# A change to a kernel

A Trainium2 kernel in Tile for eight cores. Each change is traced through the code before it is run; then its result is given, and at the end why.

## The inputs

From the reference program:

~~~python
kernel_name = 'mk_seq_postln_d1_jaxref_r8_cdbf9e'
_drawn_inputs = setup_float32
def setup_float32(seed: int=0):
    np.random.seed(seed)
    _w = jnp.asarray
    def _L0_attn_setup():
        import jax, jax.numpy as jnp
        import numpy as np
        N_HEADS = 16
        HEAD_DIM = 64
        DIM = 128
        BATCH = 2
        SEQ = 256
        key = jax.random.key(0)
        ks = jax.random.split(key, 6)
        hd = N_HEADS * HEAD_DIM
        scale_in = 1.0 / np.sqrt(DIM)
        scale_out = 1.0 / np.sqrt(hd)
        return {'x': jax.random.normal(ks[0], (BATCH, SEQ, DIM), dtype=jnp.float32), 'Wq': jax.random.normal(ks[1], (DIM, hd), dtype=jnp.float32) * scale_in, 'Wk': jax.random.normal(ks[2], (DIM, hd), dtype=jnp.float32) * scale_in, 'Wv': jax.random.normal(ks[3], (DIM, hd), dtype=jnp.float32) * scale_in, 'Wo': jax.random.normal(ks[4], (hd, DIM), dtype=jnp.float32) * scale_out, 'bo': jnp.zeros((DIM,), dtype=jnp.float32)}
    _L0_attn_in = _L0_attn_setup()
    def _L0_ffn_setup():
        import jax, jax.numpy as jnp
        import numpy as np
        TOP_K = 2
        key = jax.random.key(0)
        k1, k2, k3, k4 = jax.random.split(key, 4)
        B, S, H, F, E = (2, 256, 128, 352, 8)
        hidden_states = jax.random.normal(k1, (B, S, H), dtype=jnp.float32)
        wqkv = jax.random.normal(k2, (3 * E, H), dtype=jnp.float32) * 0.02
        w1 = jax.random.normal(k3, (E, 2 * F, H), dtype=jnp.float32) * 0.02
        w2 = jax.random.normal(k4, (E, H, F), dtype=jnp.float32) * 0.02
        return {'hidden_states': hidden_states, 'wqkv': wqkv, 'w1': w1, 'w2': w2}
    _L0_ffn_in = _L0_ffn_setup()
    _d = {'L0_attn_x': _L0_attn_in['x'], 'L0_attn_Wq': _L0_attn_in['Wq'], 'L0_attn_Wk': _L0_attn_in['Wk'], 'L0_attn_Wv': _L0_attn_in['Wv'], 'L0_attn_Wo': _L0_attn_in['Wo'], 'L0_attn_bo': _L0_attn_in['bo'], 'L0_ffn_wqkv': _L0_ffn_in['wqkv'], 'L0_ffn_w1': _L0_ffn_in['w1'], 'L0_ffn_w2': _L0_ffn_in['w2']}
    _x0 = _d['L0_attn_x']
    _d['L0_attn_x'] = jax.random.normal(jax.random.fold_in(jax.random.key(0), 1), (2, 1024, 128), dtype=_x0.dtype)
    del _x0
    return _d
def setup_float32(seed=0):
    import zlib
    import numpy as np
    out = dict(_drawn_inputs(seed))
    spreads = {'L0_attn_bo': (0.0, 0.1)}
    factors = {'L0_ffn_wqkv': 8.0, 'L0_ffn_w1': 8.0, 'L0_ffn_w2': 8.0}
    for name, (base, spread) in spreads.items():
        noise = np.random.default_rng([zlib.crc32(name.encode()), seed]).standard_normal(out[name].shape)
        drawn = base * np.exp(spread * noise) if base else spread * noise
        out[name] = jnp.asarray(drawn.astype(out[name].dtype))
    for name, factor in factors.items():
        out[name] = (out[name] * factor).astype(out[name].dtype)
    return out
def setup_inputs():
    return {k: jnp.asarray(v).astype(jnp.bfloat16) for k, v in setup_float32(0).items()}
~~~

## The kernel

This version passes the check below. Parts that the changes do not touch are left out, as marked.

~~~python
from concourse import bass, mybir
from concourse.kernels.custom_comms.mesh import tile_mesh_allgather_device, tile_mesh_alltoall_device
from concourse.libnrt import PhysicalAddress, get_dma_mask_from_physical, logical_to_physical_core_id
F32, F16, BF16 = mybir.dt.float32, mybir.dt.float16, mybir.dt.bfloat16
ACT = mybir.ActivationFunctionType
ALU = mybir.AluOpType
AX = mybir.AxisListType.X
ENG = mybir.EngineType
def input_shard_spec():
    heads = ("core_b", "hbm")
    return {
        "L0_attn_x": ("core_a", None, None),
# ... lines 13 to 17 left out
def kernel(tc, ins, outs):
    nc = tc.nc
    x, Wq, Wk, Wv, Wo = (ins["L0_attn_" + n] for n in ("x", "Wq", "Wk", "Wv", "Wo"))
    bo, wqkv, w1, w2 = ins["L0_attn_bo"], ins["L0_ffn_wqkv"], ins["L0_ffn_w1"], ins["L0_ffn_w2"]
# ... lines 22 to 26 left out
    ):
        warm = cp.tile([1, 1], F32, name="warm")
# ... lines 29 to 43 left out
        nc.sync.dma_start(out=bo_s[:], in_=bo[:].unsqueeze(0))
# ... lines 45 to 54 left out
        nc.scalar.activation(warm[:], warm[:], ACT.Exp)
        idf = cp.tile([128, 128], F32, name="idf")
        nc.gpsimd.memset(idf[:], 0.0)
        V = cp.tile([128, 8, 4, 65], F16, name="V")
# ... lines 59 to 61 left out
        xm = []
        for i in range(2):
            t = cp.tile([128, 128], BF16, name=f"xm{i}")
            src = x[0, i * 512:(i + 1) * 512, :].rearrange("(p t) d -> t p d", t=4)
            nc.gpsimd.dma_start(out=t[:], in_=src[bass.ds(j, 1), :, :].rearrange("t p d -> (t p) d"))
            xm.append(t[:])
# ... lines 68 to 70 left out
        idh = cp.tile([128, 128], F16, name="idh")
# ... lines 72 to 78 left out
        kT = [cp.tile([128, 1024], F16, name=f"kT{h}") for h in range(2)]
        qT = [cp.tile([128, 1024], F16, name=f"qT{h}") for h in range(2)]
        wrT = cp.tile([128, 24], F32, name="wrT")
        wrc = cp.tile([128, 24], F32, name="wrc")
        wo_x = cp.tile([128, 2, 152], F16, name="wo_x")
        woT = cp.tile([128, 2, 128], F32, name="woT")
        xbT = cp.tile([128, 128], F32, name="xbT")
        boT = cp.tile([128, 1], F32, name="boT")
        mones = cp.tile([128, 128], F32, name="mones")
        nc.gpsimd.memset(mones[:], -1.0)
        send1 = [wp.tile([128, PZ[i] // 128, WID[GRP[i]]], F16, name=f"send1_{i}") for i in range(NP)]
        recv1 = [wp.tile([128, 4, WID[i]], F16, name=f"recv1_{i}") for i in range(2)]
        send2 = [wp.tile([128, 128], BF16, name=f"send2_{i}") for i in range(2)]
        recv2 = [wp.tile([128, 8, 128], BF16, name=f"recv2_{i}") for i in range(2)]
        rall = wp.tile([128, 32], F32, name="rall")
        for t in recv2:
            nc.gpsimd.memset(t[:], 0.0)
        bads = wp.tile([1, 8, 1], F32, name="bads")
# ... lines 97 to 103 stand in the diff
            exact(tc, nc, locals())
PZ = (512, 256, 256)
NP = len(PZ)
Q0 = tuple(sum(PZ[:i]) for i in range(NP))
GRP = (0, 1, 1)
WID = (128, 152)
PIECES = ((0,), (1, 2))
TOK = (slice(0, 128), slice(0, 64), slice(64, 128))
FO = (0, 128, 224)
RC = tuple(q // 32 for q in Q0)
POOL_SMALL = 0.16
# ... lines 115 to 122 stand in the diff
class Plan:
    def __init__(self):
        self.ops, self.prod, self.filler = [], {}, None
    def op(self, eng, dur, prio, fn, r=(), w=(), alloc=(), use=(), lat=None, ch=None, alts=None):
        if PRIO:
            prio = PRIO[len(self.ops)]
        if ch:
            eng, dur, uses = alts[CHOICE.get(ch, 0)]
            use = use if uses else ()
        deps = [d for k in r for d in self.prod[k]]
        i = len(self.ops)
        tiles = (*alloc, *use)
        for t in tiles:
            t.ops.append(i)
        for t in use:
            deps.append(t.ops[0])
        self.ops.append(dict(eng=eng, dur=dur, prio=prio, fn=fn, deps=sorted(set(deps) - {i}), alloc=alloc, lat=LAT[eng] if lat is None else lat, ch=ch, alts=alts))
        for k in w:
            self.prod.setdefault(k, []).append(i)
        return i
    def fill(self, t, t1, held, keep, end, order):
# ... lines 144 to 146 left out
        for k in BANKS["b"]:
            us = held[k].ops if k in held else ()
            if k not in keep and all(u in end and end[u] + self.ops[u]["lat"] <= t for u in us):
# ... lines 150 to 152 left out
                self.ops.append(dict(eng="PE", dur=0.14 * count, prio=99, fn=lambda: self.filler(h, count), deps=[], alloc=(), lat=LAT["PE"]))
                end[i] = t + 0.14 * count
                order.append((t, i))
# ... lines 156 to 160 left out
    def run(self):
        ops, end, order = self.ops, {}, []
        n = len(ops)
        free, held = {}, {}
        left, users, dep_t = [len(o["deps"]) for o in ops], [[] for _ in ops], [0.0] * n
        for i, o in enumerate(ops):
            for d in o["deps"]:
                users[d].append(i)
        ready = {i for i in range(n) if not left[i]}
        while ready:
# ... lines 171 to 175 left out
            best, cands, pick = None, [], {}
            for i in ready:
                o = ops[i]
                t = max(free.get(o["eng"], 0.0), dep_t[i])
                taken = []
                for a in o["alloc"]:
                    fits = [(banks[k], k) for k in BANKS[a.ring] if k in banks and k not in taken]
# ... lines 183 to 185 left out
                    taken.append(k)
# ... lines 187 to 192 left out
            t0, _, i = min(cands)
            eng = ops[i]["eng"]
            lim = t0 + WINDOW.get(eng, 0.0)
            _, i, t0 = min((p, q, t) for t, p, q in cands if t <= lim and ops[q]["eng"] == eng)
# ... lines 197 to 210 left out
        assert all(i in end for i in range(n))
        self.end = end
        return order
def sends(arm, parts, sem):
    base = arm.logical - arm.logical % 8
    src = arm.pa.phys
    taken, res = 0, []
    for rank, s, d, n in parts:
        dst = logical_to_physical_core_id(base + rank, arm.node_id_4, trn_type="TRN2")
# ... lines 220 to 229 left out
def exact(tc, nc, L):
    g = lambda *ns: [L[n] for n in ns]
    wp, ps, x, out, pid = g("wp", "ps", "x", "out", "pid")
    xT, wq_s, wk_s, wv_s, w1T, w2T, wo_s, bo_s, wrT = g("xT", "wq_s", "wk_s", "wv_s", "w1T", "w2T", "wo_s", "bo_s", "wrT")
    idf, idb, iota, ones, nhalf = g("idf", "idb", "iota", "ones", "nhalf")
    mm, DV, AC, PO = nc.tensor.matmul, nc.vector, nc.scalar, nc.gpsimd
    made = {}
    def sb(name, shape, dtype=F32):
        if name not in made:
            made[name] = wp.tile(list(shape), dtype, name="ex_" + name)
        return made[name]
# ... lines 241 to 243 left out
        return ps.tile(list(shape), F32, name=f"b{bank[0] % 4}")
# ... lines 245 to 250 left out
        for hp in range(2):
# ... lines 252 to 260 left out
    a, aT, p, pT, nm, rsum, rinv = (sb(n, s) for n, s in (("a", [128, 256]), ("aT", [128, 2, 128]), ("p", [128, 1024]), ("pT", [128, 512]), ("nm", [128, 1]), ("rsum", [128, 1]), ("rinv", [128, 1])))
# ... lines 262 to 300 left out
        DV.bn_stats(out=st[:], in_=src)
        DV.bn_aggr(out=mv[:], in_=st[:])
# ... lines 303 to 306 left out
    with tc.For_i(0, 256, 128) as u0:
# ... lines 308 to 326 left out
        DV.tensor_tensor(o[:], m[:, 0:8].unsqueeze(2).to_broadcast(B3), m[:, 8:16].unsqueeze(1).to_broadcast(B3), op=ALU.mult)
        DV.tensor_reduce(mx[:], o[:], op=ALU.max, axis=AX)
        DV.tensor_tensor(o[:], o[:], mx[:].unsqueeze(2).to_broadcast(B3), op=ALU.subtract)
        AC.activation(e[:], o[:], ACT.Exp)
        DV.tensor_reduce(mx[:], e[:], op=ALU.add, axis=AX)
        DV.tensor_tensor(e[:], e[:], m[:, 16:24].unsqueeze(1).to_broadcast(B3), op=ALU.mult)
        DV.tensor_reduce(l[:], e[:], op=ALU.add, axis=AX)
        DV.reciprocal(mx[:], mx[:])
        DV.tensor_tensor(l[:], l[:], mx[:], op=ALU.mult)
        DV.max(out=v8[:], in_=l[:])
        DV.max_index(out=i8[:], in_max=v8[:], in_values=l[:])
        DV.tensor_tensor(d[:, 0:1], v8[:, 0:1], v8[:, 1:2], op=ALU.subtract)
        AC.activation(d[:, 1:2], d[:, 0:1], ACT.Tanh, scale=0.5)
        DV.tensor_scalar(d[:, 2:3], d[:, 1:2], 0.5, 0.5, op0=ALU.mult, op1=ALU.add)
        DV.tensor_scalar(d[:, 3:4], d[:, 1:2], -0.5, 0.5, op0=ALU.mult, op1=ALU.add)
        DV.tensor_scalar(gt[:], iota[:], i8[:, 0:1], None, op0=ALU.is_equal)
        DV.tensor_scalar(l[:], iota[:], i8[:, 1:2], None, op0=ALU.is_equal)
        DV.tensor_scalar(gt[:], gt[:], d[:, 2:3], None, op0=ALU.mult)
        DV.scalar_tensor_tensor(gt[:], l[:], d[:, 3:4], gt[:], op0=ALU.mult, op1=ALU.add)
        for ex in range(8):
            r, th, hb = psum([128, 128]), sb("th", [128, 384]), sb("hb", [128, 384], BF16)
# ... lines 348 to 352 left out
            AC.activation(th[:], hg[:, 0, 0:384], ACT.Tanh, scale=0.5)
            DV.scalar_tensor_tensor(th[:], th[:], 1.0, hg[:, 0, 0:384], op0=ALU.add, op1=ALU.mult)
            DV.scalar_tensor_tensor(hb[:], th[:], 0.5, hg[:, 1, 0:384], op0=ALU.mult, op1=ALU.mult)
            for c in range(3):
                mm(r[:], lhsT=hb[:, c * 128:(c + 1) * 128], rhs=w2T[:, c, ex * 128:(ex + 1) * 128], start=(c == 0), stop=(c == 2))
            DV.scalar_tensor_tensor(x1[:], r[:], gt[:, ex:ex + 1], x1[:], op0=ALU.mult, op1=ALU.add)
        layernorm(x1[:], y16[:, bass.ds(u0, 128)])
    tile_mesh_allgather_device(tc, every[:], y16[:], "R p f -> S p R f", replica_groups=[list(range(8))])
    nc.sync.dma_start(out=out[:, :, :].rearrange("b (k u p) d -> p (b k) u d", k=4, u=2), in_=every[:].rearrange("p r (u d) -> p r u d", u=2))
def body(tc, nc, cc, L):
    g = lambda *ns: [L[n] for n in ns]
    cp, wp, ps = g("cp", "wp", "ps")
    warm, junk, xT, wq_s, wk_s, wv_s, w1T, w2T, wo_s, bo_s, wr_s, xm = g("warm", "junk", "xT", "wq_s", "wk_s", "wv_s", "w1T", "w2T", "wo_s", "bo_s", "wr_s", "xm")
    idf, idb, idh, ones, nhalf, iota, V, kT, qT, wrT, wrc, mones, wo_x, woT, xbT, boT = g("idf", "idb", "idh", "ones", "nhalf", "iota", "V", "kT", "qT", "wrT", "wrc", "mones", "wo_x", "woT", "xbT", "boT")
    send1, recv1, send2, recv2, rall, out = g("send1", "recv1", "send2", "recv2", "rall", "out")
    mm = nc.tensor.matmul
    DV, AC, PO = nc.vector, nc.scalar, nc.gpsimd
    P = Plan()
    cnt = [0]
    def sb(shape, dtype=F32, name="t"):
        cnt[0] += 1
        return wp.tile(list(shape), dtype, name=f"{name}_{cnt[0]}")
    def get(h):
        if h.t is None:
            h.t = ps.tile(list(h.shape), h.dtype, name=h.bank)
        return h.t
    def op(eng, dur, prio, fn, alloc=(), **kw):
        def go():
            for a in alloc:
                get(a)
            fn()
        return P.op(eng, dur, prio, go, alloc=alloc, **kw)
    dve = lambda n: (64 + n) / 960
    act = lambda n: 0.055 + n / 1200
    cost = {"DVE": dve, "ACT": act}
    def copy(eng):
        return AC.copy if eng == "ACT" else DV.tensor_copy
    pick = lambda ch: CHOICE.get(ch, 0)
# ... lines 391 to 396 stand in the diff
        h = Tl("b", [128, hi - lo])
        xs = [f"xT{c}" for c in range(lo // 512, (hi + 511) // 512)]
        def m():
            mm(h.t[:], lhsT=w[:, hp * 128:(hp + 1) * 128], rhs=xT[:, lo:hi], start=True, stop=True)
        ch = f"ev{dn}{hp}_{lo}"
        order = (eng, "ACT" if eng == "DVE" else "DVE")
        def ev():
            o, e = dst[hp][:, lo:hi], copy(order[pick(ch)])
# ... lines 405 to 410 left out
        op("PE", (hi - lo) / 1700 + 0.03, prio, m, alloc=(h,), r=[wn] + xs)
        ws = [f"{dn}{hp}_{c}" for c in range(lo // 128, hi // 128)]
        op(eng, cost[eng](hi - lo), prio, ev, use=(h,), w=ws, ch=ch, alts=[(e, cost[e](hi - lo), 1) for e in order])
    def first_q():
        o = qT[0][:, 0:512].rearrange("c (t p) -> c t p", t=4)
        for u, eng in ((0, "DVE"), (1, "ACT")):
            h = Tl("b", [128, 256])
            op("PE", 0.22, -10 + 0.1 * u, lambda u=u, h=h: mm(h.t[:], lhsT=wq_s[:, 0:128], rhs=xT[:, u * 256:u * 256 + 256], start=True, stop=True),
               alloc=(h,), r=["wq", "xT0"])
            op(eng, cost[eng](256), -10 + 0.1 * u, lambda u=u, h=h, eng=eng: copy(eng)(o[:, :, u * 64:u * 64 + 64], h.t[:].rearrange("c (p t) -> c t p", t=4)),
               use=(h,), w=[f"q0_{c}" for c in range(4)])
    def heat(prio, count, n=512):
        h = Tl("b", [128, 512])
        def go():
            for _ in range(count):
                mm(h.t[:, 0:n], lhsT=junk[:, 0:128], rhs=junk[:, 0:n], start=True, stop=True)
        op("PE", 0.43 * count * n / 512, prio, go, alloc=(h,), r=["junk"])
    heat(-20, 5)
    def filler(h, count):
        t = get(h)
        for _ in range(count):
            mm(t[:, 0:256], lhsT=junk[:, 0:128], rhs=junk[:, 0:256], start=True, stop=True)
    P.filler = filler
    def vproj(tp, prio):
# ... lines 435 to 438 left out
        op("PE", 0.3, prio, m, alloc=(h,), r=["wv", f"xT{tp // 2}"])
        cp_op(f"v{tp}", 512, prio, lambda: V[:, 2 * tp:2 * tp + 2, :, 0:64], lambda: h.t[:].rearrange("p (t h d) -> p t h d", t=2, h=4), "DVE",
# ... lines 441 to 454 left out
    def prep():
        h = Tl("b", [128, 24], BF16)
        op("PE", 0.07, 12, lambda: nc.tensor.transpose(h.t[:], wr_s[:], idb[0:24, 0:24]), alloc=(h,), r=["wr", "id"])
        op("DVE", dve(24), 12, lambda: DV.tensor_copy(wrT[:], h.t[:]), use=(h,), w=["wrT"])
        c = Tl("b", [128, 24])
        op("PE", 0.25, 13, lambda: mm(c.t[:], lhsT=mones[:], rhs=wrT[:], start=True, stop=True), alloc=(c,), r=["wrT", "id"])
        op("DVE", 0.12, 13, lambda: DV.scalar_tensor_tensor(wrc[:], c.t[:], 1.0 / 128, wrT[:], op0=ALU.mult, op1=ALU.add), use=(c,), r=["wrT"], w=["wrc"])
# ... lines 462 to 465 left out
        op("PE", 0.15, 14, tr, alloc=(t,), r=["wo", "id"])
        cp_op("woT", 256, 14, lambda: woT[:], lambda: t.t[:], "DVE", use=(t,), w=["woT"])
        op("POOL", 0.66, 14.1, lambda: PO.tensor_copy(wo_x[:, :, 0:128], wo_s[:]), r=["wo"], w=["wox"])
        m = Tl("b", [128, 2, 24])
        def comp():
            for u in range(2):
                mm(m.t[:, u, :], lhsT=woT[:, u, :], rhs=wrc[:], start=True, stop=True)
        op("PE", 0.4, 14.2, comp, alloc=(m,), r=["woT", "wrc"])
        cp_op("wox2", 48, 14.2, lambda: wo_x[:, :, 128:152], lambda: m.t[:], "DVE", use=(m,), w=["wox"])
        b = Tl("b", [128, 1])
        op("PE", 0.07, 15, lambda: mm(b.t[:], lhsT=bo_s[:], rhs=ones[:, 0:1], start=True, stop=True), alloc=(b,), r=["bo", "id"])
        op("DVE", dve(4), 15, lambda: DV.tensor_copy(boT[:], b.t[:]), use=(b,), w=["boT"])
        xt = Tl("b", [128, 128], BF16)
        op("PE", 0.1, 15.1, lambda: nc.tensor.transpose(xt.t[:], xm[1], idb[:]), alloc=(xt,), r=["xm", "id"])
        op("DVE", dve(128), 15.1, lambda: DV.tensor_scalar(xbT[:], xt.t[:], boT[:, 0:1], None, op0=ALU.add), use=(xt,), r=["boT"], w=["xbT"])
# ... lines 481 to 493 stand in the diff
                    mm(s.t[:, h, c * PZ[i]:(c + 1) * PZ[i]], lhsT=kT[hp][h * 64:(h + 1) * 64, kt * 128:(kt + 1) * 128],
# ... lines 495 to 507 stand in the diff
                op("ACT", 0.48, n + 0.1 * h, lambda h=h: exp2(h), use=(s,), w=[("p", n), ("p", n, h)])
        else:
            op("ACT", 0.905, n, exp, use=(s,), w=[("p", n)])
        if k == 0:
# ... lines 512 to 517 stand in the diff
                t = get(ts[h])[:] if PZ[i] == 512 else get(ts[0])[:, h]
                for c, kt in enumerate(kts):
                    for qs in range(nq):
                        first = kt == 0 and qs == 0 and (PZ[i] == 512 or h == 0)
                        mm(t[:, qs, :], lhsT=p[0][:, h, c * PZ[i] + qs * 128:c * PZ[i] + (qs + 1) * 128], rhs=V[:, kt, 2 * hp + h, :],
                           start=first, stop=(seen[i, hp] == 8 and c == nk - 1), skip_group_check=True)
        kw = dict(alloc=tuple(ts)) if k == 0 else dict(use=tuple(ts))
        if last:
            for h in range(2):
                op("PE", 0.16, n + 0.5 + 0.1 * h, lambda h=h: av_mm((h,)), r=[("p", n, h), ("av", i, hp)] if h == 0 else [("p", n, h), ("avh", 0)], w=[("avh", h)], **kw)
        else:
            op("PE", 0.29, n + 0.5, av_mm, r=[("p", n)] + [f"V{kt}" for kt in kts], w=[("av", i, hp)], **kw)
    def norm(i, hp, prio):
        nq = PZ[i] // 128
        if hp == 0:
            asb[i] = sb([128, 2, nq, 2, 64], F16, "asb")
        a = asb[i]
        ts = av[i, hp]
        if PZ[i] == 512:
            for h in range(2):
                c = RC[i] + (hp * 2 + h) * 4
                r = rall[:, c:c + 4]
                op("DVE", 0.09, prio, lambda h=h, r=r: DV.reciprocal(r, ts[h].t[:, :, 64]), use=(ts[h],), r=[("av", i, hp)], w=[("rc", i, hp, h), "rall"])
                op("DVE", dve(256), prio, lambda h=h, r=r: DV.tensor_tensor(a[:, hp, :, h, :], ts[h].t[:, :, 0:64], r.unsqueeze(2).to_broadcast([128, 4, 64]), op=ALU.mult),
                   use=(ts[h],), r=[("rc", i, hp, h)], w=[("a", i, hp)])
        else:
            for hs in ((0, 1),) if i < NP - 1 or hp == 0 else ((0,), (1,)):
                norm_part(i, hp, prio + 0.1 * hs[0], hs)
    def norm_part(i, hp, prio, hs):
        a, t = asb[i], av[i, hp][0]
        h0, nh = hs[0], len(hs)
        c = RC[i] + hp * 4 + 2 * h0
        r = rall[:, c:c + 2 * nh].rearrange("p (h q) -> p h q", h=nh)
        ks = [("av", i, hp)] if nh == 2 else [("avh", h0)]
        op("DVE", 0.09, prio, lambda: DV.reciprocal(r, t.t[:, h0:h0 + nh, :, 64]), use=(t,), r=ks, w=[("rc", i, hp, h0), "rall"])
        op("DVE", dve(128 * nh), prio, lambda: DV.tensor_tensor(a[:, hp, :, h0:h0 + nh, :].rearrange("p q h d -> p h q d"), t.t[:, h0:h0 + nh, :, 0:64], r.unsqueeze(3).to_broadcast([128, nh, 2, 64]), op=ALU.mult),
           use=(t,), r=[("rc", i, hp, h0)], w=[("a", i, hp)])
    def transp(i, hp, prio, eng="DVE"):
        nq = PZ[i] // 128
        h = Tl("b", [128, nq, 128], F16)
        aT[i, hp] = sb([128, nq, 128], F16, "aT")
        def tr():
            for qs in range(nq):
# ... lines 561 to 570 stand in the diff
        h = Tl("b", [128, nq, wd])
        def wo(hp):
            for qs in range(nq):
                mm(h.t[:, qs, :], lhsT=aT[i, hp][:, qs, :], rhs=wo_x[:, hp, 0:wd], start=(hp + qs == 0), stop=(hp == 1), skip_group_check=True)
        def snd():
            for arm in tc.SwitchCoreId([ENG.Pool], n=256):
                r = arm.logical % 8
                jj, b4 = r % 4, r - r % 4
                if PZ[i] == 512:
                    src = [send1[i][:, k, :] for k in range(4)]
                else:
                    src = [send1[i][(k % 2) * 64:(k % 2) * 64 + 64, k // 2, :] for k in range(4)]
                cc.remote_dma_fused(sends(arm, [(b4 + k, src[k], recv1[GRP[i]][TOK[i], jj, :], 4) for k in range(4)], cc.sems[i]))
# ... lines 584 to 591 stand in the diff
        op("DMA", 0.05, prio + 0.3, lambda: cc.wait_inc(cc.sems[i], 16, acquire=[recv1[GRP[i]][TOK[i]]]), r=[("snd", i)], w=[("rcv", i)])
    lnt = {}
    def layernorm(src, dst, tag, n, prio, r, use, w):
        st, mv, ve, rs = lnt[tag] = [sb([n, c], name="ln") for c in (6, 2, 1, 1)]
        op("DVE", dve(128), prio, lambda: DV.bn_stats(out=st[:], in_=src()), r=r, use=use, w=[(tag, 0)])
        op("DVE", 0.08, prio, lambda: DV.bn_aggr(out=mv[:], in_=st[:]), r=[(tag, 0)], w=[(tag, 1)])
        op("DVE", 0.07, prio, lambda: DV.tensor_scalar(ve[:], mv[:, 1:2], 1e-5, None, op0=ALU.add), r=[(tag, 1)], w=[(tag, 2)])
        op("POOL", 0.53, prio, lambda: PO.tensor_tensor(rs[:], ve[:], nhalf[0:n, :], op=ALU.pow), r=[(tag, 2)], w=[(tag, 3)])
        ch = "ln" + tag
        nm, nb = sb([n, 1], name="ln"), sb([n, 1], name="ln")
        def when(fn):
            return lambda: fn() if pick(ch) else None
        def apply():
            if pick(ch):
                AC.activation(dst, src(), ACT.Identity, scale=rs[:, 0:1], bias=nb[:, 0:1])
            else:
                DV.tensor_scalar(dst, src(), mv[:, 0:1], rs[:, 0:1], op0=ALU.subtract, op1=ALU.mult)
        op("POOL", 0, prio, when(lambda: PO.tensor_scalar(nm[:], mv[:, 0:1], -1.0, None, op0=ALU.mult)), r=[(tag, 1)], w=[(tag, 4)], ch=ch, alts=[("NONE", 0, 0), ("POOL", 0.18, 0)])
        op("POOL", 0, prio, when(lambda: PO.tensor_tensor(nb[:], nm[:], rs[:], op=ALU.mult)), r=[(tag, 3), (tag, 4)], w=[(tag, 5)], ch=ch, alts=[("NONE", 0, 0), ("POOL", 0.16, 0)])
        op("DVE", 0, prio, apply, r=[(tag, 5)], use=use, w=w, ch=ch, alts=[("DVE", dve(256), 1), ("ACT", 0.34, 1)])
    x1, x1T, x1Tb, gate, acc = {}, {}, {}, {}, {}
    zts = {}
    def ln1(i, prio, raw=False):
        n = 128
        wd = WID[i]
        z = Tl("b", [n, wd])
        def z0():
            mm(z.t[:, 0:128], lhsT=ones[:, 0:n], rhs=bo_s[:], start=True, stop=False, skip_group_check=True)
            mm(z.t[:, 0:128], lhsT=idb[:], rhs=xm[i], start=False, stop=False, skip_group_check=True)
            if raw:
                mm(z.t[:, 128:152], lhsT=xbT[:], rhs=wrc[:], start=False, stop=False, skip_group_check=True)
# ... lines 623 to 629 stand in the diff
            cp_op(f"m0{i}", 24, prio, lambda: m0[:], lambda: z.t[:, 128:152], "DVE", use=(z,), r=[("z", i)], w=[("m0", i)])
        x1[i] = sb([n, 128], name="x1")
        layernorm(lambda: z.t[:, 0:128], x1[i][:], f"a{i}", n, prio, [("z", i)], (z,), [("x1", i)])
        h = Tl("b", [128, n])
        x1T[i], x1Tb[i] = sb([128, n], name="x1T"), sb([128, n], BF16, name="x1Tb")
        op("PE", 0.12, prio, lambda: nc.tensor.transpose(h.t[:], x1[i][:], idf[0:n, 0:n]), alloc=(h,), r=[("x1", i), "id"])
        cp_op(f"x1Tb{i}", n, prio, lambda: x1Tb[i][:], lambda: h.t[:], "DVE", use=(h,), w=[("x1Tb", i)])
        if not raw:
            cp_op(f"x1T{i}", n, prio + 0.01, lambda: x1T[i][:], lambda: h.t[:], "DVE", use=(h,), w=[("x1T", i)])
    def router(i, prio, use_exp):
        n = 128
        h = Tl("b", [n, 24])
        T = lambda s=(n, 8, 8), d=F32: sb(s, d, "r")
        B3 = [n, 8, 8]
        K = lambda k: ("r", i, k)
        m, o, mx, e, s, ev, l, v8, d, td = T((n, 24)), T(), T((n, 8)), T(), T((n, 8)), T(), T((n, 8)), T((n, 8)), T((n, 1)), T((n, 1))
        raw = i in zts
        if not raw:
            op("PE", 0.18, prio, lambda: mm(h.t[:], lhsT=x1T[i][:], rhs=wrT[:], start=True, stop=True), alloc=(h,), r=[("x1T", i), "wrT"])
        def dv(n_, fn, r, w, pr=prio):
            op("DVE", dve(n_), pr, fn, r=[K(x) for x in r], w=[K(w)])
        if raw:
            _, mv, _, rs = lnt[f"a{i}"]
            m, v2, rq, rh = zts[i], T((n, 1)), T((n, 1)), T((n, 1))
            P.prod[K("m")] = P.prod[("m0", i)]
            op("DVE", 0.07, prio, lambda: DV.tensor_scalar(v2[:], mv[:, 1:2], 2.0, 2e-5, op0=ALU.mult, op1=ALU.add), r=[(f"a{i}", 1)], w=[K("v2")])
            op("DVE", 0.08, prio, lambda: DV.reciprocal(rq[:], v2[:]), r=[K("v2")], w=[K("rq")])
            op("POOL", POOL_SMALL, prio, lambda: PO.tensor_scalar(rh[:], rs[:], 0.5, None, op0=ALU.mult), r=[(f"a{i}", 3)], w=[K("rh")])
        else:
            op("DVE", 0.09, prio, lambda: DV.tensor_copy(m[:], h.t[:]), use=(h,), w=[K("m")])
        o2 = T()
        dv(64, lambda: DV.tensor_tensor(o[:], m[:, 0:8].unsqueeze(2).to_broadcast(B3), m[:, 8:16].unsqueeze(1).to_broadcast(B3), op=ALU.mult), ["m"], "o")
# ... lines 662 to 673 stand in the diff
            dv(64, lambda: DV.tensor_reduce(s1[:], e2[:], op=ALU.add, axis=AX), ["e2"], "s1")
            dv(8, lambda: DV.tensor_scalar(s[:], s1[:], -4.0, None, op0=ALU.add), ["s1"], "s")
        sr, l0 = T((n, 8)), T((n, 8))
        op("DVE", 0.12, prio, lambda: DV.reciprocal(sr[:], s[:]), r=[K("s")], w=[K("sr")])
        dv(64, lambda: DV.tensor_reduce(l0[:], ev[:], op=ALU.add, axis=AX), ["ev"], "l0")
# ... lines 679 to 685 stand in the diff
            c = f"r{i}{name}"
            op("POOL", 0, prio, lambda: fn((PO, DV)[pick(c)]), r=[K(x) for x in r], w=[K(name)], ch=c, alts=[("POOL", d_pool, 0), ("DVE", d_dve, 0)])
        small("a1", lambda E: E.tensor_scalar(a1[:], iota[0:n, :], i8[:, 0:1], 0.5, op0=ALU.is_equal, op1=ALU.mult), ["i8"], 0.28, 0.13)
        small("a2", lambda E: E.tensor_scalar(a2[:], iota[0:n, :], i8[:, 1:2], 0.5, op0=ALU.is_equal, op1=ALU.mult), ["i8"], 0.28, 0.13)
        small("dh", lambda E: E.tensor_tensor(dh[:], a1[:], a2[:], op=ALU.subtract), ["a1", "a2"], 0.16, 0.08)
        small("ch", lambda E: E.tensor_tensor(ch[:], a1[:], a2[:], op=ALU.add), ["a1", "a2"], 0.16, 0.08)
        gate[i] = T((n, 8))
        op("DVE", 0.15, prio, lambda: DV.scalar_tensor_tensor(gate[i][:], dh[:], td[:, 0:1], ch[:], op0=ALU.mult, op1=ALU.add),
           r=[K("td"), K("dh"), K("ch")], w=[("gate", i)])
    hsb = {}
    def ffn_slot(i, chunks, ring, prio, after=()):
        n, half = 128, 2
        groups = [chunks[q:q + half] for q in range(0, len(chunks), half)]
        h = Tl(ring, [128, len(groups), 2, 256])
        for gi, cs in enumerate(groups):
            slot_part(i, h, gi, cs, prio + 0.02 * gi, after)
    def slot_part(i, h, gi, cs, prio, after):
        n = 128
        N = n * len(cs)
        A = lambda w: h.t[:, gi, w, 0:N]
        hb = sb([128, N], BF16, "h")
        def hm():
            for w in range(2):
                for q, (e, c) in enumerate(cs):
                    o = e * 704 + w * 352 + FO[c]
                    mm(A(w)[:, q * n:(q + 1) * n], lhsT=w1T[:, 0, o:o + 128], rhs=x1Tb[i][:], start=True, stop=True)
        tag = ("f", i, cs[0])
# ... lines 713 to 729 stand in the diff
        half = 2
        ch = [(e, c) for e in range(8) for c in range(3)]
        k, q, o = 0, 0, 0
        while k < 24:
            ring = rings[q % len(rings)]
            m = min(half * (2 if ring == "s" else 1), 24 - k)
            ffn_slot(i, ch[k:k + m], ring, prio + step * k)
            k, q = k + m, q + 1
# ... lines 738 to 740 left out
        ffn_y(i, list(range(8)), prio + step * 24)
    def ffn_o(i, es, prio, on_pe=False):
        n = 128
        t = Tl("b", [n, len(es), 128])
        def om():
            for q, e in enumerate(es):
                for c in range(3):
                    mm(t.t[:, q, :], lhsT=hsb[i, (e, c)], rhs=w2T[:, c, e * 128:(e + 1) * 128], start=(c == 0), stop=(c == 2))
        op("PE", 0.067 * 3 * len(es), prio, om, alloc=(t,), r=[("h", i, e, c) for e in es for c in range(3)] + ["w2z"] + ([] if on_pe else [("gate", i)]))
        if on_pe:
            ob = sb([n, len(es), 128], BF16, "ob")
            c = f"o{i}_{es[0] // 2}"
            G = lambda: gate[i][:, es[0]:es[0] + 2].unsqueeze(2)
            def scaled(q):
                AC.activation(ob[:, q, :], t.t[:, q, :], ACT.Copy, scale=gate[i][:, es[q]:es[q] + 1])
            def first():
                if pick(c) == 0:
                    scaled(0)
                else:
                    DV.tensor_tensor(ob[:], t.t[:], G().to_broadcast([n, 2, 128]), op=ALU.mult)
            def second():
                if pick(c) == 0:
                    scaled(1)
            ws = [("ob", i, e) for e in es]
            op("ACT", 0.25, prio, first, use=(t,), r=[("gate", i)], w=ws, ch=c, alts=[("ACT", 0.25, 1), ("DVE", dve(256), 1)])
            op("ACT", 0.25, prio, second, use=(t,), r=[("gate", i)], w=ws, ch=c, alts=[("ACT", 0.25, 1), ("NONE", 0, 0)])
            for q, e in enumerate(es):
                osb[i, e] = ob[:, q, :]
            return
        for q, e in enumerate(es):
            a, ka = acc.get(i, (x1[i], ("x1", i)))
            b = sb([n, 128], name="acc")
            op("DVE", 0.27, prio, lambda q=q, e=e, a=a, b=b: DV.scalar_tensor_tensor(b[:], t.t[:, q, :], gate[i][:, e:e + 1], a[:], op0=ALU.mult, op1=ALU.add),
# ... lines 774 to 776 left out
    def ffn_y(i, es, prio):
# ... lines 778 to 780 left out
        op("PE", 0.27, prio, lambda: mm(y.t[:], lhsT=idf[:], rhs=a[:], start=True, stop=False), alloc=(y,), r=[ka, ("ob", i, es[0])])
        added = []
        def add(q):
            for u in (q, q + 1):
                added.append(u)
                mm(y.t[:], lhsT=idb[:], rhs=osb[i, es[u]], start=False, stop=(len(added) == ne))
        for q in range(0, ne, 2):
            op("PE", 0.14, prio, lambda q=q: add(q), use=(y,), r=[("ob", i, es[q]), ("ob", i, es[q + 1])], w=[("y", i)])
    def fin(i, prio):
# ... lines 790 to 795 left out
        def snd():
            for arm in tc.SwitchCoreId([ENG.Pool], n=256):
# ... lines 798 to 801 left out
        def wait():
            if i < 1:
                for arm in tc.SwitchCoreId([ENG.Pool], n=256):
# ... lines 805 to 809 left out
        op("POOL", 0.4, prio, snd, r=[("s2", i)], w=[("g", i)], lat=1.5)
        op("POOL", 0.5, prio + 0.1, wait, r=[("g", i)], w=[("gw", i)])
        op("SP", 0.6, prio + 0.2, store, r=[("gw", i)])
    def flags(prio):
        fa, fb, fn, bad = sb([128, 32], name="fl"), sb([128, 32], name="fl"), sb([128, 1], name="fl"), sb([1, 1], name="fl")
        bads, badi = g("bads", "badi")
        op("DVE", 0.1, prio, lambda: DV.tensor_scalar(fa[:], rall[:], 4.0, None, op0=ALU.is_le), r=["rall"], w=["fa"])
        op("DVE", 0.15, prio, lambda: DV.scalar_tensor_tensor(fb[:], rall[:], 1.0 / 60000.0, fa[:], op0=ALU.is_ge, op1=ALU.mult, accum_out=fn[:]), r=["fa"], w=["fn"])
        h = Tl("b", [1, 1])
        op("PE", 0.07, prio, lambda: mm(h.t[:], lhsT=fn[:], rhs=mones[:, 0:1], start=True, stop=True), alloc=(h,), r=["fn"])
        op("DVE", 0.07, prio, lambda: DV.tensor_scalar(bad[:], h.t[:], BAD_ABOVE, None, op0=ALU.is_gt), use=(h,), w=["bad"])
        sem = cc.sems[NP + 2]
        op("POOL", 1.0, prio, lambda: cc.remote_dma_broadcast_einops(bads[:], bad[:], remote_sem=sem, repeat="R p f -> S p R f"), r=["bad", ("snd", NP - 1)], w=["bads"], lat=2.0)
        op("DMA", 0.05, prio + 0.3, lambda: cc.wait_inc(sem, 16, acquire=[bads[:]]), r=["bads"], w=["badw"])
        op("DVE", 0.08, prio + 9, lambda: DV.tensor_reduce(badi[:], bads[:].rearrange("p r f -> p (r f)"), op=ALU.max, axis=AX), r=["badw"])
    for n in range(len(units)):
# ... lines 826 to 832 left out
    transp(0, 0, 10)
    transp(0, 1, 15)
    transp(1, 0, 21)
    transp(1, 1, 22.5)
    transp(2, 0, 28)
    transp(2, 1, 30, "BOTH")
    wo_send(0, 15)
    wo_send(1, 22.5)
    wo_send(2, 30, "BOTH")
# ... lines 842 to 848 stand in the diff
    ffn(1, 36, 0.05, ("s", "b"))
    flags(31)
    fin(0, 35.5)
    fin(1, 38)
    for t, i in P.run():
        P.ops[i]["fn"]()
~~~

## The check

Each version is built for the chip and then run in the instruction-level simulator with its race detector on. The run must end, and the outputs must be finite and agree with the reference within bounds. A version can fail by a data race, a semaphore race, a deadlock, NaN or inf, wrong values, a read of memory that it has not written, or a refusal by the build. The simulator fills memory that was never written with NaN and refuses most reads of bytes that still belong to an earlier tile. Tile gives a tile its slot at its first write; tiles of one tag take their slots in the order in which the code first writes them, while other ready work may be reordered; a deadlock over slots is found when the kernel is built. The race detector takes semaphore waits and drains, with what follows from them, as order. Queue order serves between TensorE's matmuls and transposes, except in the row-tile case below; on another engine it does not order a compute instruction's write after an earlier compute instruction's read, whatever the distance. It also counts as data races, when nothing orders them, two engines on one PSUM bank and 32-partition quadrant, reads included; two matmuls from different row tiles of one tiling mode into one bank and quadrant; and two Pool instructions in which different Q7 cores both read or both write the same 16 partitions, the cores being counted from each operand's start partition. A wait on an engine's compute instruction covers its earlier compute instructions. Most reads of SBUF or PSUM bytes last written under another tensor's name are refused, padding included.

## Change 1, to the kernel above

~~~diff
--- before.py
+++ after.py
@@ -97,7 +97,7 @@
         badi = wp.tile([1, 1], mybir.dt.int32, name="badi")
         shared = [t[:] for t in (*recv1, *recv2, bads)]
         with tc.collective(replica_groups=[list(range(8))], shared_outs=shared, sems=NP + 3) as cc:
-            with tc.manual_schedule(engines={ENG.PE, ENG.Activation, ENG.DVE}):
+            with tc.manual_schedule(engines={ENG.PE, ENG.Activation, ENG.DVE, ENG.Pool}):
                 body(tc, nc, cc, locals())
         v = nc.values_load(badi[0:1, 0:1], min_val=0, max_val=1)
         with tc.If(v > 0, preferred_fallthrough_block=False):
@@ -115,8 +115,37 @@
 LAT = {"NONE": 0.0, "PE": 0.2, "ACT": 0.2, "DVE": 0.14, "POOL": 0.12, "SP": 0.0, "DMA": 0.0}
 BANKS = {"s": ("s0", "s1"), "b": ("b0", "b1", "b2", "b3")}
 WINDOW = {"PE": 0.25, "ACT": 0.3, "DVE": 0.05}
-PRIO = ()
-CHOICE = {}
+PRIO = (
+    -100, -100, -100, -100, -100, -100, -100, -100, -100, -100, -100, -100, -100, 196.11, -90, 15.744, -90, -83.911, -56.625, 254.98, -43.055, 29.861,
+    -24.362, -39.094, 7.222, -89.767, 8.174, -80.509, -89.41, 241.393, 37.459, 25.193, -39.031, -77.908, 28.102, 282.71, 241.122, 117.454, 185.328,
+    229.662, 424.436, 148.077, 76.783, 232.136, 5.441, 240.407, 28.103, -14.18, -77.908, 284.855, 71.454, -87.707, 100.823, 256.803, 111.177, 184.451,
+    -90, -15.474, 55.23, -84.131, 240.406, -70.79, -72.437, -41.115, -86.388, -87.06, 38.867, -86.732, -72.776, -90, -69.861, -77.067, 18.286,
+    -80.024, -72.224, -19.853, 4.763, -60.926, -89.684, 254.685, -67.533, -14.978, 374.716, 31.542, 252.31, -71.63, -90, 26.934, -63.728, -80.696,
+    -18.32, 6.395, -76.383, 122.593, 65.831, 30.112, 70.563, -90, -86.731, 84.832, 20.902, -14.979, -77.397, -16.957, 44.286, 499.233, 76.676, 75.607,
+    14.604, 442.359, 437.924, 196.111, 80.259, 67.882, 63.574, 195.751, -17.375, 1545.77, 42.585, -11.675, 12.82, 37.629, -67.475, 37.63, 66.372,
+    -88.682, -35.493, 43.471, 174.989, -90, 513.985, 254.79, -14.979, -70.842, -86.785, -58.153, 175.397, -67.196, 14.731, -78.728, 19.963, -88.004,
+    82.301, 32.256, 15.745, -80.025, 41.239, -80.51, -89.574, 77.845, 73.72, 125.291, 81.876, -58.154, 333.964, 236.003, -90, -78.082, 94.077, 80.26,
+    -89.669, 42.188, -72.156, 12.859, 258.227, -71.157, 140.099, 155.313, -84.456, 685.836, -89.984, -89.999, -30.387, 37.63, -83.693, -21.664, -90,
+    513.984, 72.121, -65.828, 92.728, 25.412, -59.395, -66.9, 33.766, 216.785, 246.799, 42.087, -77.42, 42.509, 80.496, 102.095, 84.57, 45.86,
+    -78.573, -72.155, -86.067, 43.471, 40.024, 32.892, 148.255, -21.7, 19.868, 1254.89, 172.234, 44.287, 55.772, 376.183, 198.381, -56.584, -33.875,
+    253.065, -24.329, -89.359, 86.345, -55.642, 404.008, -56.35, 94.717, 374.128, -49.792, -73.599, -47.088, 428.01, -56.997, 104.854, 274.596,
+    -44.381, -90, -85.585, -82.468, -88.659, 688.312, 257.046, 189.511, 32.188, -86.426, -67.293, -57.744, 69.077, 397.137, 497.128, 258.913, 17.219,
+    -72.223, 240.275, 82.759, 29.236, 43.47, -72.265, 30.881, 1256.82, 123.388, 1381.71, 125.862, -69.862, 82.53, 232.465, 15.914, 16.551, -19.019,
+    17.359, 172.233, 84.233, 1254.89, -88.24, -89.038, 396.219, -89.83, -19.852, -29.817, 187.088, 245.688, 442.838, 1549.9, -90, 98.429, 216.31,
+    40.023, 245.268, 280.713, 438.423, 157.454, 215.632, -63.914, 95.119, -89.358, 236.763, 249.956, 147.782, 123.482, 67.441, 44.921, 18.492,
+    123.387, 125.161, 174.77, 24.654, 215.669, -84.883, -84.883, 50.017, -87.831, 386.469, -87.831, -89.854, 94.739, 36.095, 74.954, -82.843, -40.555,
+    24.222, -87.015, -9.366, -7.54, 69.076, -85.583, 150.68, -90, -9.365, 1203.74, -90, -17.376, 11.504, -47.864, 41.43, 43.469, -77.198, -85.148,
+    -90, -11.325, -3.939, -7.539, 44.84, -21.966, 20.352, -13.566, 47.658, 1257.26, 88.727, 377.054, 35.899, 40.428, 435.028, 251.14, 238.242,
+    -14.978, 258.46, 2020.02, 2020.02, -70.873, 148.048, -36.306, -80.403, 83.502, 84.386, 77.95, 123.766, 1256.26, 250.96, 440.359, 15.459, 407.997,
+    256.933, 124.59, 37.629, -34.119, -90, 52.329, 1546.91, 23.984, 48.295, -90, 184.452, 173.118, 240.274, -14.977, 238.378, 23.82, -14.978, 79.292,
+    26.879, 31.18, -47.831, 387.195, 85.261, -89.853, 15.337, -81.753, -83.091, -83.09, 84.829, 172.193, 321.169, 406.036, 352.252, 717.003, 442.839,
+    1681.2, 383.863, -68.826, 41.431, -89.475, 61.682, -90, 191.923, 18.859, 584.184, 41.775, -89.829, 2018.67, -84.13, 238.241, 252.222, 376.119,
+    43.472, 80.259, -90, -90, -87.706, -76.223, 252.223, 31.285, -47.646, 25.195, 44.932, 257.649,
+)
+CHOICE = {
+    "evk0_0": 1, "evk0_128": 1, "aT20": 1, "aT21": 1, "x1Tb0": 1, "o0_0": 1, "f0_6": 1, "f0_7": 1, "o0_2": 1, "x1Tb1": 1, "f1_3": 1, "f1_5": 2,
+    "f1_6": 1, "o1_2": 1, "o1_3": 1,
+}
 class Tl:
     def __init__(self, ring, shape, dtype=F32):
         self.ring, self.shape, self.dtype, self.ops, self.t = ring, shape, dtype, [], None
@@ -391,6 +420,9 @@
     def cp_op(ch, n, prio, dst, src, first, **kw):
         order = (first, "ACT" if first == "DVE" else "DVE")
         op(first, cost[first](n), prio, lambda: copy(order[pick(ch)])(dst(), src()), ch=ch, alts=[(e, cost[e](n), 1) for e in order], **kw)
+    def whole_copy(ch, durs, prio, dst, src, **kw):
+        op("ACT", 0, prio, lambda: AC.copy(dst(), src()) if pick(ch) == 0 else None, ch=ch, alts=[("ACT", durs[0], 1), ("NONE", 0, 0)], **kw)
+        op("DVE", 0, prio, lambda: DV.tensor_copy(dst(), src()) if pick(ch) else None, ch=ch, alts=[("NONE", 0, 0), ("DVE", durs[1], 1)], **kw)
     for k, t in (("junk", 0.45), ("xT0", 2.7), ("xT1", 4.2), ("wk", 2.85), ("wq", 2.85), ("wv", 3.4), ("wo", 5.0), ("wr", 6.0), ("bo", 6.0), ("w1", 11.0), ("w2", 14.0), ("id", 5.0), ("xm", 8.0)):
         P.ready_at(k, t)
     def proj(w, wn, dst, dn, hp, lo, hi, eng, prio):
@@ -481,13 +513,17 @@
         op("POOL", 0.95, 13, lambda: PO.memset(w2T[0:32, 2, :], 0.0), r=["w2"], w=["w2z"])
     prep()
     units = [(i, hp, k) for i in range(NP) for hp in range(2) for k in range(8 * PZ[i] // 512)]
-    asb, aT, av, ring, seen = {}, {}, {}, [0], {}
+    asb, aT, av, seen, slot_of = {}, {}, {}, {}, {}
+    ring = list(range(6))
     def unit(n):
         i, hp, k = u = units[n]
         nk, nq = 512 // PZ[i], PZ[i] // 128
         s = Tl("s", [128, 2, 512])
         kts = [k * nk + c for c in range(nk)]
         p = []
+        def p_slot():
+            slot_of[n] = ring.pop(0) if ring else len(slot_of)
+            return wp.tile([128, 2, 512], F16, name=f"p_{slot_of[n]}")
         def s_mm():
             for c, kt in enumerate(kts):
                 for h in range(2):
@@ -495,13 +531,12 @@
                        rhs=qT[hp][h * 64:(h + 1) * 64, Q0[i]:Q0[i] + PZ[i]], start=True, stop=True)
         op("PE", 0.37, n - 2, s_mm, alloc=(s,), w=["last_s"] if n == len(units) - 1 else [], r=[f"k{hp}_{kt}" for kt in kts] + [f"q{hp}_{c}" for c in range(Q0[i] // 128, (Q0[i] + PZ[i]) // 128)])
         def exp():
-            p.append(wp.tile([128, 2, 512], F16, name=f"p_{ring[0] % 12}"))
-            ring[0] += 1
+            p.append(p_slot())
             AC.activation(p[0][:], s.t[:], ACT.Exp, scale=0.125)
         last = n == len(units) - 1
         def exp2(h):
             if not p:
-                p.append(wp.tile([128, 2, 512], F16, name=f"p_{ring[0] % 12}"))
+                p.append(p_slot())
             AC.activation(p[0][:, h, :], s.t[:, h, :], ACT.Exp, scale=0.125)
         if last:
             for h in range(2):
@@ -512,6 +547,8 @@
             av[i, hp] = [Tl("b", [128, 4, 65]) for _ in range(2)] if PZ[i] == 512 else [Tl("b", [128, 2, 2, 65])]
         ts = av[i, hp]
         def av_mm(hs=(0, 1)):
+            if hs[-1] == 1:
+                ring.append(slot_of.pop(n))
             if hs[0] == 0:
                 seen[i, hp] = seen.get((i, hp), 0) + nk
             for h in hs:
@@ -561,10 +598,9 @@
                 nc.tensor.transpose(h.t[:, qs, :], asb[i][:, hp, qs, :, :].rearrange("p h d -> p (h d)"), idh[:])
         op("PE", 0.068 * nq, prio, tr, alloc=(h,), r=[("a", i, hp), "id"])
         if eng == "BOTH":
-            for q, e in enumerate(("ACT", "DVE")):
-                op(e, cost[e](128), prio, lambda q=q, e=e: copy(e)(aT[i, hp][:, q, :], h.t[:, q, :]), use=(h,), w=[("aT", i, hp)])
+            whole_copy(f"aT{i}{hp}", (0.27, 0.2), prio, lambda: aT[i, hp][:], lambda: h.t[:], use=(h,), w=[("aT", i, hp)])
         else:
-            cp_op(f"aT{i}{hp}", 128 * nq, prio, lambda: aT[i, hp][:], lambda: h.t[:], eng, use=(h,), w=[("aT", i, hp)])
+            cp_op(f"aT{i}{hp}", 128 * nq if eng == "ACT" else 64 * nq, prio, lambda: aT[i, hp][:], lambda: h.t[:], eng, use=(h,), w=[("aT", i, hp)])
     def wo_send(i, prio, eng="DVE"):
         nq = PZ[i] // 128
         wd = WID[GRP[i]]
@@ -584,8 +620,7 @@
         for hp in range(2):
             op("PE", 0.068 * nq * wd / 128, prio + 0.01 * hp, lambda hp=hp: wo(hp), r=[("aT", i, hp), "wox"], w=[("wo", i, hp)], **(dict(alloc=(h,)) if hp == 0 else dict(use=(h,))))
         if eng == "BOTH":
-            for q, e in enumerate(("ACT", "DVE")):
-                op(e, cost[e](wd), prio + 0.1, lambda q=q, e=e: copy(e)(send1[i][:, q, :], h.t[:, q, :]), use=(h,), r=[("wo", i, 1)], w=[("s1", i)])
+            whole_copy(f"s1{i}", (act(2 * wd), dve(2 * wd)), prio + 0.1, lambda: send1[i][:], lambda: h.t[:], use=(h,), r=[("wo", i, 1)], w=[("s1", i)])
         else:
             cp_op(f"s1{i}", wd * nq, prio + 0.1, lambda: send1[i][:], lambda: h.t[:], eng, use=(h,), r=[("wo", i, 1)], w=[("s1", i)])
         op("POOL", 0.4, prio, snd, r=[("s1", i)], w=[("snd", i)], lat=1.2)
@@ -623,7 +658,7 @@
         def z1():
             for k in range(4):
                 mm(z.t[:], lhsT=idh[:], rhs=recv1[i][:, k, :], start=False, stop=(k == 3), skip_group_check=True)
-        op("PE", 0.3 if raw else 0.15, prio, z0, alloc=(z,), r=["xm", "bo", "id"] + (["xbT", "wrc"] if raw else []) + [("rcv", p) for p in PIECES[i][:-1]] + [("snd", PIECES[i][-1])])
+        op("PE", 0.5 if raw else 0.15, prio, z0, alloc=(z,), r=["xm", "bo", "id"] + (["xbT", "wrc"] if raw else []) + [("rcv", p) for p in PIECES[i][:-1]] + [("snd", PIECES[i][-1])])
         op("PE", 0.3 * wd / 128, prio, z1, use=(z,), r=[("rcv", p) for p in PIECES[i]], w=[("z", i)])
         if raw:
             m0 = zts[i] = sb([n, 24], name="m0")
@@ -662,12 +697,12 @@
         dv(64, lambda: DV.tensor_reduce(mx[:], o[:], op=ALU.max, axis=AX), ["o"], "mx")
         dv(64, lambda: DV.tensor_tensor(o2[:], o[:], mx[:].unsqueeze(2).to_broadcast(B3), op=ALU.subtract), ["mx"], "o2")
         if use_exp:
-            op("ACT", 0.11, prio, lambda: AC.activation(e[:], o2[:], ACT.Exp), r=[K("o2")], w=[K("e"), "exp_done"])
+            op("ACT", 0.15, prio, lambda: AC.activation(e[:], o2[:], ACT.Exp), r=[K("o2")], w=[K("e"), "exp_done"])
             dv(64, lambda: DV.tensor_reduce(s[:], e[:], op=ALU.add, axis=AX), ["e"], "s")
             dv(64, lambda: DV.tensor_tensor(ev[:], e[:], m[:, 16:24].unsqueeze(1).to_broadcast(B3), op=ALU.mult), ["e"], "ev")
         else:
             th, e1, e2, s1 = T(), T(), T(), T((n, 8))
-            op("ACT", 0.11, prio, lambda: AC.activation(th[:], o2[:], ACT.Tanh, scale=rq[:, 0:1]), r=[K("o2"), K("rq")], w=[K("th")])
+            op("ACT", 0.24, prio, lambda: AC.activation(th[:], o2[:], ACT.Tanh, scale=rq[:, 0:1]), r=[K("o2"), K("rq")], w=[K("th")])
             dv(64, lambda: DV.tensor_scalar(e1[:], th[:], -1.0, 1.0, op0=ALU.mult, op1=ALU.add), ["th"], "e1")
             op("DVE", 0.47, prio, lambda: DV.reciprocal(e2[:], e1[:]), r=[K("e1")], w=[K("e2")])
             op("DVE", 0.2, prio, lambda: DV.scalar_tensor_tensor(ev[:], e2[:], -0.5, m[:, 16:24].unsqueeze(1).to_broadcast(B3), op0=ALU.add, op1=ALU.mult), r=[K("e2")], w=[K("ev")])
@@ -679,7 +714,7 @@
         dv(8, lambda: DV.tensor_tensor(l[:], l0[:], sr[:], op=ALU.mult), ["l0", "sr"], "l")
         dv(8, lambda: DV.max(out=v8[:], in_=l[:]), ["l"], "v8")
         dv(8, lambda: DV.tensor_tensor(d[:], v8[:, 0:1], v8[:, 1:2], op=ALU.subtract), ["v8"], "d")
-        op("ACT", 0.06, prio, lambda: AC.activation(td[:], d[:], ACT.Tanh, scale=rh[:, 0:1] if raw else 0.5), r=[K("d")] + ([K("rh")] if raw else []), w=[K("td")])
+        op("ACT", 0.1, prio, lambda: AC.activation(td[:], d[:], ACT.Tanh, scale=rh[:, 0:1] if raw else 0.5), r=[K("d")] + ([K("rh")] if raw else []), w=[K("td")])
         i8, a1, a2, dh, ch = T((n, 8), mybir.dt.uint32), T((n, 8)), T((n, 8)), T((n, 8)), T((n, 8))
         dv(8, lambda: DV.max_index(out=i8[:], in_max=v8[:], in_values=l[:]), ["v8"], "i8")
         def small(name, fn, r, d_pool, d_dve):
@@ -713,17 +748,17 @@
         kw = dict(alloc=(h,)) if gi == 0 else dict(use=(h,))
         op("PE", 2 * len(cs) * max(0.036, n / 2000), prio, hm, r=[("x1Tb", i), "w1", *after], w=[(tag, "pe")], **kw)
         ws = [("h", i, *c) for c in cs]
-        c = f"f{i}_{(cs[0][0] * 3 + cs[0][1]) // 2}"
-        tb, gb = (sb([128, N], BF16, "tb"), sb([128, N], BF16, "gb")) if pick(c) else (None, None)
-        th = None if pick(c) else sb([128, N], name="th")
+        cn = f"f{i}_{(cs[0][0] * 3 + cs[0][1]) // 2}"
+        tb, gb = (sb([128, N], BF16, "tb"), sb([128, N], BF16, "gb")) if pick(cn) else (None, None)
+        th = None if pick(cn) else sb([128, N], name="th")
         def mult():
-            if pick(c) == 0:
+            if pick(cn) == 0:
                 DV.tensor_tensor(hb[:], th[:], A(1), op=ALU.mult)
             else:
-                (PO if pick(c) == 1 else DV).tensor_tensor(hb[:], tb[:], gb[:], op=ALU.mult)
-        op("ACT", act(N), prio, lambda: AC.activation((tb if pick(c) else th)[:], A(0), ACT.Silu), use=(h,), r=["tab", (tag, "pe")], w=[tag])
-        op("ACT", act(N), prio, lambda: AC.copy(gb[:], A(1)) if pick(c) else None, use=(h,), r=[(tag, "pe")], w=[tag], ch=c, alts=[("NONE", 0, 0), ("ACT", act(N), 1), ("ACT", act(N), 1)])
-        op("DVE", dve(N), prio, mult, use=(h,), r=[tag], w=ws, ch=c, alts=[("DVE", dve(N), 1), ("POOL", 0.07 + 0.0022 * N, 0), ("DVE", 0.07 + N / 1920, 0)])
+                (PO if pick(cn) == 1 else DV).tensor_tensor(hb[:], tb[:], gb[:], op=ALU.mult)
+        op("ACT", act(N), prio, lambda: AC.activation((tb if pick(cn) else th)[:], A(0), ACT.Silu), use=(h,), r=["tab", (tag, "pe")], w=[tag])
+        op("ACT", act(N), prio, lambda: AC.copy(gb[:], A(1)) if pick(cn) else None, use=(h,), r=[(tag, "pe")], w=[tag], ch=cn, alts=[("NONE", 0, 0), ("ACT", act(N), 1), ("ACT", act(N), 1)])
+        op("DVE", dve(N), prio, mult, use=(h,), r=[tag], w=ws, ch=cn, alts=[("DVE", dve(N), 1), ("POOL", 0.07 + 0.0022 * N, 0), ("DVE", 0.07 + N / 1920, 0)])
         for q, c in enumerate(cs):
             hsb[i, c] = hb[:, q * n:(q + 1) * n]
     def ffn(i, prio, step, rings):
@@ -842,7 +877,7 @@
     ln1(0, 19)
     router(0, 21, True)
     junk1 = sb([1, 1], name="junk1")
-    op("ACT", 1.35, 31.1, lambda: AC.activation(junk1[:], warm[:], ACT.Silu), r=["exp_done", ("p", len(units) - 1)], w=["tab"])
+    op("ACT", 1.38, 31.1, lambda: AC.activation(junk1[:], warm[:], ACT.Silu), r=["exp_done", ("p", len(units) - 1)], w=["tab"])
     ffn(0, 31.5, 0.06, ("s", "b"))
     ln1(1, 32, raw=True)
     router(1, 32.1, False)
~~~

### Trace

1. The hunks, in order.
- `manual_schedule` gains `ENG.Pool`: Pool's body instructions follow the emitted order.
- `PRIO` and `CHOICE` are filled.
- `whole_copy` is new: two planned ops, one of them empty.
- `ring`, `slot_of` and `p_slot` replace the count modulo 12 for tags `p_k`, each [128, 2, 512] F16, 2 KiB a partition.
- `exp` and `exp2` call `p_slot`; `av_mm` returns the slot.
- In `transp` and `wo_send` the "BOTH" halves become one whole copy each (`aT[2,hp]`, `send1_2`).
- Durations change in `transp`, `ln1`, `router` and `junk1`.
- `slot_part` renames `c` to `cn`.

2. `PRIO` changes emission order, so could an op be emitted before the op that writes what it reads? The planner takes ops from `ready`, seeded with `if not left[i]`, so the order respects every declared dependency, and `P.ops[i]["fn"]()` emits in that order. Undeclared dependencies, held until now only by priority, are the danger.
- `wo` reads `aT[i, hp]` and `wo_x`, with r `("aT", i, hp), "wox"`. "wox" has two producers, the Pool copy and `wox2`, and `deps = [d for k in r for d in self.prod[k]]` takes both.
- Raw `z0` reads `xbT` and `wrc`; both are in its list. `z1` names all its `("rcv", p)`.
- `apply` reads `rs`, `mv` and `z`. It names `(tag, 5)`, whose op names `(tag, 3)` and `(tag, 4)` even when its engine is "NONE", so the chain back to `("z", i)` holds.
- In `router`, `ev` reads `m` and names only `e2`; `e2` follows `e1`, `th`, `o2`, `mx`, `o`, and `o` names `m`. `gate` names `td`, `dh` and `ch`.
- `ffn_o` names its `("h", i, e, c)` and "w2z". Its scaling op names `("gate", i)` and has `use=(t,)`, which adds the allocating matmul.

3. One gap appears. The last unit is n = 31 (16 + 8 + 8 units), i = 2, hp = 1, k = 3, kts 6 and 7. Its `av_mm` lists `("p", n, h)` and `("av", i, hp)` but no `V6` or `V7`. The units in `("av", 2, 1)` are k = 0..2, needing V0..V5. Hence the plan alone does not force `vproj(3)` first. To fail, that projection would have to come after unit 31's exponential, although units of the seven earlier (i, hp, k) runs also need V6 and V7 for their outputs. It is a possible order, not a shown one: which `PRIO` entry belongs to it depends on counts in lines left out. With 32 units of work in front, it is improbable.

4. Does PSUM accumulation survive reordering? For i = 0 the k = 0 unit allocates `ts`, and later units get `deps.append(t.ops[0])`, so kt = 0 with `start=first` leads. For i = 1, 2 the tile [128, 2, 2, 65] is 1040 B, in one bank; the only start is h = 0, qs = 0, kt = 0. The PSUM page of the Trainium skill says that this clears the bits of the whole bank in the written quadrants, and a later matmul without it overwrites where the bit is clear. So the remaining slices begin cleanly, and units k = 1.. may come in any order. `seen` counts kts at emission: 8 × 1 for i = 0, 4 × 2 for i = 1, so `stop` falls on the last emitted. `wo` and `ffn_y` likewise put the start on the allocating op, and `len(added) == ne` counts at emission.

5. The `p` slots by hand. `ring` = [0..5]. First exp emitted: `ring.pop(0)` gives 0; the second gives 1. When that unit's `av_mm` is emitted, `hs[-1] == 1`, so slot 0 goes to the tail. If six are live, `ring` is empty; the right side is evaluated before the insertion, so `len(slot_of)` is 6, a fresh tag `p_6`, and with seven live it is 7. An empty list means every slot so far is live, so the number is always new. Last unit: `exp2(0)` takes the slot, `exp2(1)` finds `p` filled, `av_mm((0,))` has hs[-1] = 0 and keeps it, `av_mm((1,))` returns it, and `("avh", 0)` orders those two. A reused tag is first written after its old reader was emitted, so the slot wait points backward. Twelve tags fitted before; more than twelve live would add 2 KiB each, and the number live cannot be formed from the printed lines.

6. Does `whole_copy` lose a wait? Choice 0 uses the ACT op with `use=(h,)`; the DVE op becomes "NONE" with `use = ()`. `CHOICE` sets `aT20` and `aT21` to 1, DVE; `s12` is absent, so ACT writes `send1[2]` whole from [128, 2, 152]. Both ops list w, so `wo` and `snd` wait on the real one. The empty op does nothing whenever it runs. Both engines may read PSUM and write SBUF.

7. Was the rename needed? `mult` reads its name when emitted, after `for q, c in enumerate(cs)` rebinds `c` to a tuple. The old `pick(c)` would then return 0, harmless with `CHOICE` empty but now `th` would be None. `cn` is never rebound. In `ffn_o`, `c` in `om` is local and the list uses a comprehension, so `first` and `second` keep the string.

8. The moved operands. "f0_6", "f0_7", "f1_3", "f1_6" are 1: ACT writes `tb` and `gb` from PSUM, then Pool multiplies SBUF with SBUF, touching no PSUM. "f1_5" is 2: DVE does the same. `mult` names `tag`, written by both ACT ops. `tb` plus `gb` is 512 + 512 B, `th` was 1024 B: no growth. "o0_0" makes DVE write both halves of `ob`, and `second` returns None. "evk0_0" swaps the copying engine; part of `ev` is left out.

9. Can Pool's fixed order hang? Each receive wait names its own `("snd", i)`, and `wait` in `fin` names `("g", i)`. All eight cores emit one plan, so every core sends piece i before it waits for it, and no wait points forward in the shared order. Body Pool operands with a Q7 split begin at partition 0, so the cores' partitions agree. How the builder treats `SwitchCoreId` inside a manually ordered Pool is not printed.

10. Bank slots: a bank is given to a new tile only through the planner's `held` test, partly left out; the printed part of `fill` requires every user in `end`. Tiles are then claimed in emission order, after their predecessors' accesses, so no slot cycle appears. The length of `PRIO` begins with 13 entries of -100, matching the 13 `ready_at` keys; the rest cannot be counted against hidden ops.

11. Weighing. No fault is established. The riskiest new access is the reuse of `p_k` under a new order, closed by `ring.append(slot_of.pop(n))` running only when the last reader is emitted. Remaining doubts are the missing V6/V7 names, the number of live `p` tiles and Pool's manual order around the switches. The forecast is a pass.

Verdict before the run: it passes the check (chance of passing: 75 in 100).

### Result

The version passed the check.

## Why change 1 passed

A near version deadlocked:

~~~text
concourse.bass_interp.DeadlockException: Deadlock detected!
Tile p_11_997 (needed by I-998, InstActivation from kernel.py::532) is waiting for a slot of tag 'p_11' (without tag= or offset=, a tile's tag is its name) of pool 'work' (bufs=1); all of that tag's slots are held by p_11_516.
Tile s1_1023 (needed by I-1024, InstMatmult from kernel.py::526) is waiting for a slot of tag 's1' (without tag= or offset=, a tile's tag is its name) of pool 'ps' (bufs=1); all of that tag's slots are held by s1_717.
If the tiles on a line above must be live at the same time, raise bufs= for their tag or give some of them another tag.
[cut]
~~~

From that version to this one:

~~~diff
--- before.py
+++ after.py
@@ -514,5 +514,6 @@
     prep()
     units = [(i, hp, k) for i in range(NP) for hp in range(2) for k in range(8 * PZ[i] // 512)]
-    asb, aT, av, ring, seen = {}, {}, {}, [0], {}
+    asb, aT, av, seen, slot_of = {}, {}, {}, {}, {}
+    ring = list(range(6))
     def unit(n):
         i, hp, k = u = units[n]
@@ -521,4 +522,7 @@
         kts = [k * nk + c for c in range(nk)]
         p = []
+        def p_slot():
+            slot_of[n] = ring.pop(0) if ring else len(slot_of)
+            return wp.tile([128, 2, 512], F16, name=f"p_{slot_of[n]}")
         def s_mm():
             for c, kt in enumerate(kts):
@@ -528,11 +532,10 @@
         op("PE", 0.37, n - 2, s_mm, alloc=(s,), w=["last_s"] if n == len(units) - 1 else [], r=[f"k{hp}_{kt}" for kt in kts] + [f"q{hp}_{c}" for c in range(Q0[i] // 128, (Q0[i] + PZ[i]) // 128)])
         def exp():
-            p.append(wp.tile([128, 2, 512], F16, name=f"p_{ring[0] % 12}"))
-            ring[0] += 1
+            p.append(p_slot())
             AC.activation(p[0][:], s.t[:], ACT.Exp, scale=0.125)
         last = n == len(units) - 1
         def exp2(h):
             if not p:
-                p.append(wp.tile([128, 2, 512], F16, name=f"p_{ring[0] % 12}"))
+                p.append(p_slot())
             AC.activation(p[0][:, h, :], s.t[:, h, :], ACT.Exp, scale=0.125)
         if last:
@@ -545,4 +548,6 @@
         ts = av[i, hp]
         def av_mm(hs=(0, 1)):
+            if hs[-1] == 1:
+                ring.append(slot_of.pop(n))
             if hs[0] == 0:
                 seen[i, hp] = seen.get((i, hp), 0) + nk
~~~

The change emits exponentials and their readers in a planned order set by `PRIO`, on engines whose order is fixed. The weak place is the tag of `p`, whose slot frees only after its last reader.

The near version named the tile `p_{ring[0] % 12}`, a count that ignores readers. Its message says `p_11_997` waits while `p_11_516` holds the only slot (`bufs=1`). Tag `p_11` goes to the 12th and 24th calls of `exp` in emission order; `exp2`, for the last of the 32 units, does not advance the count. Counted from the diff's line numbers, `kernel.py::532` is the activation in `exp` and `kernel.py::526` is the matmul in `s_mm`. The tensor queue runs in emitted order and stands at `I-1024`, which waits for the slot of `s1_717`, so the `av_mm` that has still to read `p_11_516` must stand behind it. `s1_717` is likely read by the blocked activation `I-998`, or by work that waits behind it. The message is cut, so the rest of the cycle is inferred.

The passing version gives a number back only in `if hs[-1] == 1: ring.append(slot_of.pop(n))`, run when the last reading matmul is emitted. Hence `ring.pop(0)` yields a tag not used before, or one whose last reader already precedes the new write. With `ring` empty, every number used is live, so `len(slot_of)` is an unused tag. The slot wait therefore always points backward.

The deciding rule, tiles of one tag holding a slot until released, is in the message; the backward order comes from the code. The near version yields no program, so nothing would reach a chip.

The trace in hindsight. Step 5 decided it, and its account of the slots holds. False words elsewhere:
- Step 1: "aT[2,hp]".
- Step 6: "`aT20` and `aT21` to 1, DVE". `transp(2, 0, 28)` uses `cp_op` with DVE first, so choice 1 puts `aT20` on ACT; only `aT21` is DVE.
- Step 3: "32 units of work in front". Unit 31 has 31 before it.

The pass settles step 3's V6/V7 doubt for this order, the space for the live `p` tiles, and Pool's manual order around the switches. Steps 3, 8, 9 and 10 touched left-out lines; step 3's "improbable" was a guess.

To carry over. When a change reorders instructions on manually ordered engines, check for each reused tag with `bufs=1` that it is handed out only after its previous tile's last reader has been emitted; a fixed modulo count does not by itself ensure this.
